# A change to a kernel

A Trainium2 kernel in raw Bass. Each change is traced through the code before it is run; then its result is given, and at the end why.

## The inputs

From the reference program:

~~~python
kernel_name = 'mk_adaln_d2_jaxref_r8_e86b7f'
~~~

The reference program's inputs, by name, type and shape:

~~~text
L0_attn_x: float32 [8, 1024, 128]
L0_attn_Wq: float32 [512, 128]
L0_attn_Wk: float32 [512, 128]
L0_attn_Wv: float32 [1024, 128]
L0_ffn_w_q: float32 [128, 2048]
L0_ffn_bn_gamma: float32 [2048]
L0_ffn_bn_beta: float32 [2048]
L0_ffn_keys: float32 [8, 32, 2, 128]
L0_ffn_down_embed: float32 [1024, 128]
L0_ffn_up_embed: float32 [1024, 128]
L0_c: float32 [8, 128]
L0_wmod: float32 [128, 768]
L1_attn_W_qkva: float32 [384, 128]
L1_attn_gamma: float32 [128]
L1_ffn_W_r: float32 [128, 128]
L1_ffn_W_k: float32 [128, 128]
L1_ffn_W_v: float32 [128, 128]
L1_ffn_mu_r: float32 [128]
L1_ffn_mu_k: float32 [128]
L1_c: float32 [8, 128]
L1_wmod: float32 [128, 768]
~~~

## The kernel

This version passes the check below. Parts that the changes do not touch are left out, as marked.

~~~python
from contextlib import ExitStack
import concourse.bass as bass
from concourse import mybir
P = 128
B, N, D = 8, 1024, 128
TB = N // P
TT = B * TB
H, R = 8, 64
G = 16
NK, TOPK = 32, 8
LAG, DEEP = 5, 8
ROW_STEPS = (3, 4, 5, 6, 7, 8, 11, 12)
# ... lines 13 to 15 left out
HALF = N // 2
# ... lines 17 to 37 left out
def build_attention(nc, x_dram, cT, wmod, w_qk, wv, xt, last_gate, ones, ident, ident_dram, half_neg, bank2, ring, obank, x_scratch):
    with ExitStack() as ctx:
# ... lines 40 to 131 left out
        def iteration_uses(b, h):
            g, last = b * H + h, b == B - 1
            more = not (last and h == H - 1)
            found = []
            for s in range(2 * TB):
                if s in ROW_STEPS and more:
                    found += [("a", g + 1, ROW_STEPS.index(s), k) for k in range(2)]
                if s in (OUT_0, OUT_1) and g > 0:
                    found += [("o", g - 1, int(s == OUT_1))]
                if s == WEIGHTS and more:
# ... lines 142 to 144 left out
                if s == MAXIMA and more:
# ... lines 146 to 185 left out
        def _(sp):
# ... lines 187 to 189 left out
            sp.dma_start(ident[:], ident_dram).then_inc(w_loaded, 16)
# ... lines 191 to 267 left out
        def _(act):
# ... lines 269 to 306 left out
            def exponentials(b, h, s):
                g, i = b * H + h, s % DEEP
                if s % 2 == 0 and (g or s >= DEEP):
                    act.wait_ge(product_done, 2 * TB * g + s - DEEP + 2)
                if g or s >= 4:
                    behind, at = step_before(s, 4)
                    act.wait_ge(low_ready, lows_done(g - behind, at))
                act.wait_ge(st_full[s % 4], 4 * g + s // 4 + 1)
                nc.scalar.activation(probs[:, s % 4, :], st[s % 4], ACT.Exp)
                nc.scalar.activation(probs_h[:, i, :], st[s % 4], ACT.Exp).then_inc(st_free[s % 4], 1)
            def body(b, first, last):
                for h in range(H):
                    more = not (last and h == H - 1)
                    for s in range(2 * TB):
                        exponentials(b, h, s)
# ... lines 322 to 325 left out
                        if s == WEIGHTS and more:
# ... lines 327 to 329 left out
                        if s == MAXIMA and more:
# ... lines 331 to 346 left out
        def _(dve):
# ... lines 348 to 426 left out
            def output_turns(link):
                last = ident[:, P - 1:P]
                diag = spread(ident[:], 1, B)
# ... lines 430 to 481 left out
            def body(b, first, last):
                for h in range(H):
                    g, more = b * H + h, not (last and h == H - 1)
                    for s in range(2 * TB):
                        if s == 1 and more and g:
# ... lines 487 to 489 left out
                        if s in ROW_STEPS and more:
                            row_maxima(b, h + 1, ROW_STEPS.index(s))
# ... lines 492 to 495 left out
                        if h == H - 1 and not last and s in (0, 3, 9, 10):
                            gated_values(b + 1, (0, 3, 9, 10).index(s))
# ... lines 498 to 515 left out
            for t in w_out:
                nc.vector.tensor_copy(t[:, D:D + 1], ident[:, P - 1:P]).then_inc(w_split, 1)
# ... lines 518 to 520 left out
            link(nc.vector.tensor_copy(ident_r[:], ident[:]))
# ... lines 522 to 542 left out
        def _(pe):
# ... lines 544 to 550 left out
            def turn_h(b, ahead):
                for k in range(2):
                    pe.wait_ge(normed_ready, 2 * (b + ahead) + k + 1)
                    at = located(b, "t", ahead, k)
                    bank = take(b, at)
                    for i in range(4):
                        mm = nc.tensor.transpose(bank[:, i * P:(i + 1) * P], x1_next[:, 4 * k + i, :], ident[:])
                    give(at, mm)
# ... lines 559 to 581 left out
            def turn_max(b, h):
                pe.wait_ge(max_ready, b * H + h + 1)
                for k in range(2):
                    at = located(b, "r", h, k)
                    bank = take(b, at)
                    for i in range(4):
                        mm = nc.tensor.matmul(bank[0:1, i * P:(i + 1) * P], row_max[:, 4 * k + i:4 * k + i + 1], ident_r[:], start=True, stop=True)
                    give(at, mm)
# ... lines 590 to 610 left out
            def outputs(b, h, half):
# ... lines 612 to 616 left out
                for j in (3, 0, 1, 2):
                    out = bank[:, 0:D + 1] if j == 3 else obank[half][:, j * (D + 1):(j + 1) * (D + 1)]
                    mm = nc.tensor.matmul(out, sums[half][:, j * P:(j + 1) * P], w_out[h % 2][:], start=True, stop=True)
                    if j == 3:
                        give(at, mm)
                mm.then_inc(o_full, 1)
            def body(b, first, last):
                for h in range(H):
                    more = not (last and h == H - 1)
                    for s in range(2 * TB):
                        scores(b, h, s)
                        if s in ROW_STEPS and more:
                            score_rows(b, h + 1, ROW_STEPS.index(s))
# ... lines 630 to 632 left out
                        if s in (OUT_0, OUT_1) and b * H + h:
                            outputs(b, h - 1, int(s == OUT_1))
                        if s == WEIGHTS and more:
                            weights_of(b, h + 1)
                        if s == WEIGHTS and h == H - 2 and not last:
                            turn_h(b, 1)
                        if s == MAXIMA and more:
# ... lines 640 to 642 left out
            def modulation():
                pe.wait_ge(wmod_loaded, 16)
                pe.wait_ge(silu_ready, 1)
                for j in range(2):
                    mm = nc.tensor.matmul(bank2[1][:, j * B:(j + 1) * B], wmod_sb[:, j * D:(j + 1) * D], silu[:, 1], start=True, stop=True)
                mm.then_inc(cols_full, 1)
                for k in range(2):
                    mm = nc.tensor.matmul(bank2[0][0:B, k * HALF:k * HALF + 3 * D], silu[:, 1], wmod_sb[:, k * 3 * D:(k + 1) * 3 * D], start=True, stop=True)
                mm.then_inc(rows_full, 1)
            modulation()
            pe.wait_ge(w_loaded, 48)
            turn_h(0, 0)
# ... lines 655 to 663 left out
            for s in range(LAG):
                product(B - 1, H - 1, step_before(s, LAG)[1])
                if s == 2:
                    outputs(B - 1, H - 1, 0)
            outputs(B - 1, H - 1, 1)
def build_product_key_table(nc, a, hc, ones, half_neg, ident, banks, wide, w_eff, sim_bias, three_ones, mean_col,
                            expert_loads, count, low_iota, high_iota, slot_iota):
    ntok = TT * P
    with ExitStack() as ctx:
# ... lines 673 to 718 left out
            nc.scalar.activation(high_iota[:], count[:, 0:8], ACT.Copy).then_inc(consts_made, 1)
            nc.scalar.activation(slot_iota[:], spread(count[:, 0:SLOTS], 2, P), ACT.Copy).then_inc(consts_made, 1)
        @block.gpsimd
        def _(pool):
            pool.wait_ge(var_ready, 1)
            nc.gpsimd.tensor_tensor(var[:, 2, :], var[:, 1, :], half_neg[:, 0:G], ALU.pow).then_inc(rstd_ready, 1)
        @block.vector
        def _(dve):
            link = Chain(dve, steps, 0)
            nc.vector.tensor_reduce(tile_sum[:], hc[:].rearrange("p t d -> p d t"), AX.X, ALU.add).then_inc(tile_sum_ready, 1)
            dve.wait_ge(sum_done, 1)
            nc.vector.tensor_scalar(mean_b[:], banks[0][:, 0:D], 1.0 / ntok, None, ALU.mult).then_inc(mean_ready, 1)
            dve.wait_ge(mean_ready, 1)
            for b in range(B):
                tiles = slice(b * TB, (b + 1) * TB)
                nc.vector.tensor_tensor(hc[:, tiles, :], hc[:, tiles, :], spread(mean_b[:], 1, TB), ALU.subtract).then_inc(hc_ready, 1)
            dve.wait_ge(sum_done, 2)
            link(nc.vector.tensor_scalar(mean_col[:], banks[1][:, 0:1], 1.0 / ntok, None, ALU.mult))
            dve.wait_ge(bias_done, 1)
            bias = wide[:, 512:1024]
            link(nc.vector.tensor_copy(sim_bias[:], bias[0:96]))
            link(nc.vector.tensor_tensor(bias_left[0:96, 0], bias[0:96], sim_bias[:], ALU.subtract))
            link(nc.vector.tensor_copy(sim_bias[32:64], bias_left[32:64, 0]))
            link(nc.vector.tensor_copy(sim_bias[64:96], bias_left[64:96, 0]))
            link(nc.vector.tensor_tensor(bias_left[64:96, 1], bias_left[64:96, 0], sim_bias[64:96], ALU.subtract))
            link(nc.vector.tensor_copy(sim_bias[64:96], bias_left[64:96, 1]))
            link(nc.vector.memset(three_ones[:], 0.0))
            for r in range(3):
                nc.vector.memset(three_ones[32 * r:32 * r + 1, :], 1.0).then_inc(ones_made, 1)
            dve.wait_ge(gram_done, 1)
            nc.vector.tensor_scalar(cov[:], banks[0][:, 0:D], 1.0 / ntok, None, ALU.mult).then_inc(cov_ready, 1)
            for k in range(4):
                groups = slice(4 * k, 4 * k + 4)
                dve.wait_ge(wc_full, k + 1)
                nc.vector.tensor_tensor(prod[:], banks[2 + k % 2][:].rearrange("p (g d) -> p g d", g=4), wqT[:, groups, :], ALU.mult).then_inc(wc_read, 1)
                dve.wait_ge(wc_read, k + 1)
                link(nc.vector.tensor_reduce(var[:, 0, groups], prod[:], AX.X, ALU.add))
            nc.vector.tensor_scalar(var[:, 1, :], var[:, 0, :], BN_EPS, None, ALU.add).then_inc(var_ready, 1)
            dve.wait_ge(rstd_ready, 1)
            link(nc.vector.tensor_tensor(var[:, 3, :], var[:, 2, :], gamma[:], ALU.mult))
            nc.vector.tensor_tensor(keys_s[:], keysT[:], spread(var[:, 3, :], 2, NK), ALU.mult).then_inc(keys_ready, 1)
            dve.wait_ge(tables_done, 1)
            link(nc.vector.tensor_copy(w_eff[:], wide[:, 0:512]))
            dve.wait_ge(consts_made, 3)
            dve.wait_ge(ones_made, 3)
        @block.tensor
        def _(pe):
            pe.wait_ge(tile_sum_ready, 1)
            nc.tensor.matmul(banks[0][:, 0:D], ones[:], tile_sum[:], start=True, stop=True).then_inc(sum_done, 1)
            nc.tensor.matmul(banks[1][:, 0:1], tile_sum[:], ones[:, 0:1], start=True, stop=True).then_inc(sum_done, 1)
            pe.wait_ge(loaded, 80)
            for g in range(G):
                mm = nc.tensor.matmul(wide[:, 512 + g * NK:512 + (g + 1) * NK], spread(beta[:, g], 1, P), keysT[:, g, :], start=True, stop=True)
            mm.then_inc(bias_done, 1)
            pe.wait_ge(mean_ready, 1)
            for t in range(TT):
                if t % TB == 0:
                    pe.wait_ge(hc_ready, t // TB + 1)
                mm = nc.tensor.matmul(banks[0][:, 0:D], hc[:, t, :], hc[:, t, :], start=(t == 0), stop=(t == TT - 1))
            mm.then_inc(gram_done, 1)
            pe.wait_ge(cov_ready, 1)
            for k in range(4):
                if k >= 2:
                    pe.wait_ge(wc_read, k - 1)
                for g in range(4):
                    mm = nc.tensor.matmul(banks[2 + k % 2][:, g * D:(g + 1) * D], wq_sb[:, 4 * k + g, :], cov[:], start=True, stop=True)
                mm.then_inc(wc_full, 1)
            pe.wait_ge(keys_ready, 1)
            for g in range(G):
                mm = nc.tensor.matmul(wide[:, g * NK:(g + 1) * NK], wqT[:, g, :], keys_s[:, g, :], start=True, stop=True)
            mm.then_inc(tables_done, 1)
PAIRS = TT // 2
# ... lines 791 to 801 stand in the diff
    with ExitStack() as ctx:
        def sb(name, shape, dt=F32):
            return ctx.enter_context(nc.sbuf_tensor(name, shape, dt))
        def sem(name):
            return ctx.enter_context(nc.semaphore(name))
        low_hot = sb("low_hot", [P, P, P], F16)
        hcT = sb("hcT", [P, 2 * P])
        hT = sb("pk_hT", [P, 2 * P])
        act_g = sb("act_g", [P, 8, 2 * P])
        z = sb("z", [P, 8, 2, P])
        sims = sb("sims", [P, 2, 2, H, NK])
        top = sb("top", [P, 2, 2 * H, TOPK])
        top_i = sb("top_i", [P, 2, 2 * H, TOPK], U16)
        cand = sb("cand", [P, 2 * H, SLOTS])
        slot_ids = sb("slot_ids", [P, SLOTS, 2 * H], F16)
        best = sb("best", [P, 2 * H, TOPK])
        best_i = sb("best_i", [P, 2, TOPK, H], U16)
        hot = sb("hot", [P, SLOTS, P], F16)
        chosen_u = sb("chosen_u", [P, 3, P], U32)
        to_turn = sb("to_turn", [P, 3, P])
        expd = sb("expd", [P, 2 * H, TOPK])
        tot = sb("tot", [P, 2, 2 * H])
        ids = sb("ids", [P, 2, P, 2], F16)
        parts = sb("parts", [P, 2, P, 2], F16)
        high_hot = sb("high_hot", [P, P, 8], F16)
        value_hot = sb("value_hot", [P, P, 2, 8], F16)
        low_less = sb("low_less", [P, P])
        codes = sb("codes", [CODES, PARTS, P], F16)
        code_ready = sem("ex_code_ready")
        codes_made = sem("ex_codes_made")
        lows_full = sem("ex_lows_full")
        lows_read = sem("ex_lows_read")
        up_gated = sb("up_gated", [P, 8, D])
        gated_ready = sem("ex_gated")
        hc_stage = sb("hc_stage", [P, 2, D])
        stage_ready = sem("ex_stage")
        x_back = sem("ex_x_back")
        turns = sem("ex_turns")
        apart = sem("ex_apart")
        steps = sem("ex_steps")
        turned_h = sem("ex_turned_h")
        hcT_ready = sem("ex_hcT")
        hT_ready = sem("ex_hT")
        sims_full = sem("ex_sims_full")
        sims_read = sem("ex_sims_read")
        less_max = sem("ex_less_max")
        exp_done = sem("ex_exp")
        split_ready = sem("ex_split")
        cast_done = sem("ex_cast")
        weights_ready = sem("ex_weights")
        turned = sem("ex_turned")
        ids_ready = sem("ex_ids")
        coarse_ready = sem("ex_coarse")
        fine_ready = sem("ex_fine")
        hots_ready = sem("ex_hots")
        g_full = sem("ex_g_full")
        g_ready = sem("ex_g_ready")
        w_full = sem("ex_w_full")
        z_ready = sem("ex_z")
        out_full = sem("ex_out_full")
        out_read = sem("ex_out_read")
        sim_bank = [banks[2], banks[3]]
        turn_bank, h_bank = banks[0], banks[1]
        block = ctx.enter_context(nc.Block())
        @block.sync
        def _(sp):
            sp.dma_start(x2[:], x_scratch).then_inc(x_back, 16)
            for dst, src in later_loads:
                sp.dma_start(dst[:], src).then_inc(x_back, 16)
            sp.wait_ge(x_back, 16 + 16 * len(later_loads))
        @block.scalar
        def _(act):
            def centred(u):
                act.wait_ge(turned_h, u + 1)
                nc.scalar.activation(hcT[:], h_bank[:, 0:2 * P], ACT.Copy).then_inc(hcT_ready, 1)
            def sims_out(u, q):
                act.wait_ge(sims_full, 2 * u + q + 1)
                nc.scalar.activation(sims[:, q].rearrange("p s h k -> p (s h k)"), sim_bank[q][:], ACT.Copy).then_inc(sims_read, 1)
            def front(u):
                centred(u)
                sims_out(u, 0)
                sims_out(u, 1)
            def uncentred(u):
                nc.scalar.activation(hT[:], h_bank[:, 0:2 * P], ACT.Identity, bias=mean_col[:]).then_inc(hT_ready, 1)
            def exponentials(u):
                act.wait_ge(less_max, u + 1)
                nc.scalar.activation(expd[:], expd[:], ACT.Exp).then_inc(exp_done, 1)
            def split_ids(u):
                act.wait_ge(split_ready, u + 1)
                if not (isinstance(u, int) and u == 0):
                    act.wait_ge(code_ready, 2 * PARTS * u)
                nc.scalar.activation(to_turn[:, 0:2, :], chosen_u[:, 1:3, :], ACT.Copy).then_inc(cast_done, 1)
                nc.scalar.activation(low_less[:], chosen_u[:, 1, :], ACT.Copy, bias=-127.0).then_inc(cast_done, 1)
            def turned_ids(u):
                act.wait_ge(turned, u + 1)
                nc.scalar.activation(ids[:, 0, 0:OWN], spread(turn_bank[:, 0:OWN], 2, 2), ACT.Copy).then_inc(ids_ready, 1)
                nc.scalar.activation(ids[:, 1], spread(turn_bank[:, 128:256], 2, 2), ACT.Copy).then_inc(ids_ready, 1)
                nc.scalar.activation(parts[:, 0], spread(turn_bank[:, 256:384], 2, 2), ACT.Copy, scale=W_SCALE).then_inc(coarse_ready, 1)
            def activations(u, k):
                act.wait_ge(g_full, 2 * u + k + 1)
                nc.scalar.activation(act_g[:, 4 * k:4 * k + 4, :], wide[k][:].rearrange("p (e t) -> p e t", e=4),
                                     ACT.Gelu_apprx_tanh).then_inc(g_ready, 1)
            def lows(u, begin, end):
                for j in range(begin, end):
                    if j == 0 and not (isinstance(u, int) and u == 0):
                        act.wait_ge(w_full, 4 * u)
                    act.wait_ge(lows_full, BLOCKS * u + j + 1)
                    first = OWN + 4 * j
                    nc.scalar.activation(low_hot[:, first:first + 4, :], sim_bank[j % 2][:].rearrange("p (t m) -> p t m", t=4), ACT.Relu).then_inc(lows_read, 1)
            def middle(u, more):
                lows(u, 0, GELU_AT[0])
                activations(u, 0)
                lows(u, *GELU_AT)
# ... lines 915 to 921 stand in the diff
            nc.scalar.sem_inc(out_read, 1)
            front(0)
            uncentred(0)
            exponentials(0)
            front(1)
# ... lines 927 to 933 stand in the diff
                sims_out(u + 2, 0)
                split_ids(u + 1)
                turned_ids(u + 1)
# ... lines 937 to 949 stand in the diff
            x_top, y_top = top[:, 0], top[:, 1]
            x_id, y_id = (top_i[:, s].rearrange("p g k -> p k g") for s in range(2))
            def front(u, base):
                link = Chain(dve, steps, base)
                dve.wait_ge(sims_read, 2 * u + 2)
                nc.vector.sem_inc(apart, 1)
                for q in range(2):
                    for s in range(2):
                        for h in range(H):
                            last = nc.vector.max(top[:, s, q * H + h, :], sims[:, q, s, h, :])
                link(last)
                nc.vector.sem_inc(apart, 1)
                for q in range(2):
                    for s in range(2):
                        for h in range(H):
                            nc.vector.max_index(top_i[:, s, q * H + h, :], top[:, s, q * H + h, :], sims[:, q, s, h, :])
                nc.vector.tensor_tensor(cand[:, :, 0:8], spread(x_top[:, :, 0], 2, 8), y_top, ALU.add)
                nc.vector.tensor_tensor(cand[:, :, 8:12], spread(x_top[:, :, 1], 2, 4), y_top[:, :, 0:4], ALU.add)
                nc.vector.tensor_tensor(cand[:, :, 12:16].rearrange("p g (a b) -> p g a b", a=2), spread(x_top[:, :, 2:4], 3, 2), spread(y_top[:, :, 0:2], 2, 2), ALU.add)
                link(nc.vector.tensor_tensor(cand[:, :, 16:20], x_top[:, :, 4:8], spread(y_top[:, :, 0], 2, 4), ALU.add))
                nc.vector.sem_inc(apart, 1)
                for g in range(2 * H):
                    nc.vector.max(best[:, g, :], cand[:, g, :])
                for at, a, n in ((0, 0, 8), (8, 1, 4), (12, 2, 2), (14, 3, 2)):
                    nc.vector.scalar_tensor_tensor(slot_ids[:, at:at + n, :], spread(x_id[:, a, :], 1, n), float(NK), y_id[:, 0:n, :], ALU.mult, ALU.add)
                link(nc.vector.scalar_tensor_tensor(slot_ids[:, 16:20, :], x_id[:, 4:8, :], float(NK), spread(y_id[:, 0, :], 1, 4), ALU.mult, ALU.add))
                nc.vector.tensor_tensor(expd[:], best[:], spread(best[:, :, 0], 2, TOPK), ALU.subtract).then_inc(less_max, 1)
                nc.vector.sem_inc(apart, 1)
                for g in range(2 * H):
                    last = nc.vector.max_index(best_i[:, g // H, :, g % H], best[:, g, :], cand[:, g, :])
                link(last)
                link(nc.vector.tensor_tensor(hot[:], spread(best_i[:].rearrange("p q k h -> p (q k h)"), 1, SLOTS), slot_iota[:], ALU.is_equal))
                hot4 = hot[:].rearrange("p s (q k h) -> p (s q) k h", q=2, k=TOPK)
                link(nc.vector.tensor_tensor(hot4, hot4, spread(slot_ids[:].rearrange("p s (q h) -> p (s q) h", q=2), 2, TOPK), ALU.mult))
                dve.wait_ge(exp_done, u + 1)
                nc.vector.sem_inc(apart, 1)
                nc.vector.tensor_reduce(tot[:, 0, :], expd[:], AX.X, ALU.add).then_inc(steps, 1)
                link.n += 1
                link(nc.vector.tensor_tensor(hot[:, 0:10], hot[:, 0:10], hot[:, 10:20], ALU.add))
                nc.vector.reciprocal(tot[:, 1, :], tot[:, 0, :]).then_inc(steps, 1)
                link.n += 1
                link(nc.vector.tensor_tensor(hot[:, 0:5], hot[:, 0:5], hot[:, 5:10], ALU.add))
                link(nc.vector.tensor_tensor(hot[:, 0:2], hot[:, 0:2], hot[:, 2:4], ALU.add))
                link(nc.vector.tensor_tensor(hot[:, 0], hot[:, 0], hot[:, 1], ALU.add))
                link(nc.vector.tensor_tensor(chosen_u[:, 0, :], hot[:, 0], hot[:, 4], ALU.add))
                nc.vector.tensor_scalar(chosen_u[:, 1, :], chosen_u[:, 0, :], 127, None, ALU.bitwise_and).then_inc(steps, 1)
                link.n += 1
                nc.vector.tensor_scalar(chosen_u[:, 2, :], chosen_u[:, 0, :], 7, None, ALU.logical_shift_right).then_inc(split_ready, 1)
                nc.vector.tensor_tensor(to_turn[:, 2, :].rearrange("p (q k h) -> p q h k", q=2, k=TOPK), expd[:].rearrange("p (q h) k -> p q h k", q=2),
                                        spread(tot[:, 1, :].rearrange("p (q h) -> p q h", q=2), 3, TOPK), ALU.mult).then_inc(weights_ready, 1)
                return link.n
            def one_hots(u, base):
                link = Chain(dve, steps, base)
                dve.wait_ge(ids_ready, 2 * u + 1)
                nc.vector.tensor_tensor(low_hot[:, 0:OWN].rearrange("p t (m j) -> p t m j", j=2), spread(ids[:, 0, 0:OWN], 2, P // 2),
                                        spread(low_iota[:].rearrange("p (m j) -> p m j", j=2), 1, OWN), ALU.is_equal).then_inc(hots_ready, 1)
                dve.wait_ge(ids_ready, 2 * u + 2)
                nc.vector.tensor_tensor(high_hot[:].rearrange("p t (m j) -> p t m j", j=2), spread(ids[:, 1], 2, 4),
                                        spread(high_iota[:].rearrange("p (m j) -> p m j", j=2), 1, P), ALU.is_equal).then_inc(steps, 1)
                link.n += 1
                dve.wait_ge(coarse_ready, u + 1)
                nc.vector.scalar_tensor_tensor(parts[:, 1], spread(turn_bank[:, 256:384], 2, 2), W_SCALE, parts[:, 0], ALU.mult, ALU.subtract).then_inc(fine_ready, 1)
                dve.wait_ge(fine_ready, u + 1)
                dve.wait_ge(steps, base + link.n)
                for part in range(2):
                    last = nc.vector.tensor_tensor(value_hot[:, :, part, :].rearrange("p t (m j) -> p t m j", j=2),
                                                   high_hot[:].rearrange("p t (m j) -> p t m j", j=2), spread(parts[:, part], 2, 4), ALU.mult)
                last.then_inc(hots_ready, 1)
                return link.n
            def weigh(u):
                dve.wait_ge(g_ready, 2 * u + 2)
                for k in range(2):
                    tok = slice(64 * k, 64 * k + 64)
                    dve.wait_ge(w_full, 4 * u + 2 * k + 2)
                    for q in range(2):
                        w = wide[q][:, 512 * k:512 * k + 512].rearrange("p (t e) -> p e t", e=8)
                        nc.vector.tensor_tensor(z[:, :, q, tok], w, act_g[:, :, q * P + 64 * k:q * P + 64 * k + 64], ALU.mult).then_inc(z_ready, 1)
            n_front = front(0, 0)
            n_all = n_front + STEPS_HOTS
            with dve.Fori(0, PAIRS - 1) as u:
                base = u * n_all + n_front
                n = one_hots(u, base)
                assert n == STEPS_HOTS, n
                assert front(u + 1, base + n) == n_front
                weigh(u)
            one_hots(PAIRS - 1, (PAIRS - 1) * n_all + n_front)
            weigh(PAIRS - 1)
        @block.tensor
        def _(pe):
            def turn_h(u):
                if not (isinstance(u, int) and u == 0):
                    pe.wait_ge(hT_ready, u)
                for q in range(2):
                    src = hc[:, 2 * u + q, :] if isinstance(u, int) else hc_stage[:, q, :]
                    mm = nc.tensor.transpose(h_bank[:, q * P:(q + 1) * P], src, ident[:])
                mm.then_inc(turned_h, 1)
            def similarities(u, q):
                if q == 0:
                    pe.wait_ge(hcT_ready, u + 1)
                    if not (isinstance(u, int) and u == 0):
                        pe.wait_ge(sims_read, 2 * u)
                nc.tensor.matmul(sim_bank[q][:], hcT[:, q * P:(q + 1) * P], w_eff[:], start=True, stop=False)
                nc.tensor.matmul(sim_bank[q][:], three_ones[:], sim_bias[:], start=False, stop=True).then_inc(sims_full, 1)
            def low_square(u, j):
                if j < 2:
                    later = isinstance(u, int) and u == PAIRS - 1
                    pe.wait_ge(sims_read, 2 * u + (2 if later else 4))
                if j >= 2:
                    pe.wait_ge(lows_read, BLOCKS * u + j - 1)
                elif not (isinstance(u, int) and u == 0):
                    pe.wait_ge(lows_read, BLOCKS * u)
                part, at = j // (SHARE // 4), j % (SHARE // 4)
                if at == 0:
                    pe.wait_ge(code_ready, 2 * PARTS * u + 2 * part + 2)
                nc.tensor.matmul(sim_bank[j % 2][:], codes[:, part, :], hot_rule[:, 512 * at:512 * at + 512], start=True, stop=True).then_inc(lows_full, 1)
            def activations(u):
                pe.wait_ge(hT_ready, u + 1)
                if not (isinstance(u, int) and u == 0):
                    pe.wait_ge(z_ready, 4 * u)
                for e in range(8):
                    mm = nc.tensor.matmul(wide[e // 4][:, e % 4 * 2 * P:(e % 4 + 1) * 2 * P], downT[:, e * P:(e + 1) * P], hT[:], start=True, stop=True)
                    if e % 4 == 3:
                        mm.then_inc(g_full, 1)
                    if 1 <= e < 5:
                        low_square(u, e - 1)
                low_square(u, 4)
                low_square(u, 5)
            def turn(u):
                pe.wait_ge(weights_ready, u + 1)
                pe.wait_ge(cast_done, 2 * u + 1)
                if not (isinstance(u, int) and u == 0):
                    pe.wait_ge(out_read, u)
# ... lines 1082 to 1095 stand in the diff
                            mm = nc.tensor.matmul(wide[q][:, 8 * t:8 * t + 8], low_hot[rows, t, :], value_hot[rows, t, part, :],
# ... lines 1097 to 1143 stand in the diff
                pool.wait_ge(turned_h, u + 1)
                nc.gpsimd.sem_inc(turns, 1)
                nc.gpsimd.tensor_copy(hc_stage[:], hc[:, bass.ds(2 * u + 2, 2), :]).then_inc(stage_ready, 1)
                pool.wait_ge(stage_ready, u)
            def gate_up(b):
                gate = gate0[:, bass.ds(b, 1), :].rearrange("p o d -> p (o d)")
                nc.gpsimd.tensor_tensor(up_gated[:], up[:], spread(gate, 1, 8), ALU.mult).then_inc(gated_ready, 4)
                pool.wait_ge(gated_ready, 4 * b + 4)
            def rows_of_codes(u):
                pool.wait_ge(cast_done, 2 * u + 2)
                for part in range(PARTS):
                    if not (isinstance(u, int) and u == 0):
                        pool.wait_ge(lows_full, BLOCKS * u - BLOCKS + (part + 1) * (SHARE // 4))
                    nc.gpsimd.sem_inc(turns, 1)
                    some = slice(OWN + SHARE * part, OWN + SHARE * part + SHARE)
                    nc.gpsimd.tensor_tensor(codes[0:SHARE, part, :], to_turn[some, 0, :], low_less[some, :], ALU.mult).then_inc(code_ready, 1)
                    pool.wait_ge(code_ready, 2 * PARTS * u + 2 * part + 1)
                    nc.gpsimd.sem_inc(turns, 1)
                    nc.gpsimd.tensor_copy(codes[SHARE:2 * SHARE, part, :], to_turn[some, 0, :]).then_inc(code_ready, 1)
                    pool.wait_ge(code_ready, 2 * PARTS * u + 2 * part + 2)
            nc.gpsimd.memset(codes[:], 1.0).then_inc(codes_made, 1)
            pool.wait_ge(codes_made, 1)
            gate_up(0)
            stage(1)
            rows_of_codes(0)
            with pool.Fori(0, B - 1) as b:
                for i in range(4):
                    stage(4 * b + 2 + i)
                    rows_of_codes(4 * b + 1 + i)
                pool.wait_ge(out_full, 4 * b + 4)
                gate_up(b + 1)
            stage(PAIRS - 2)
            for u in range(PAIRS - 3, PAIRS):
                rows_of_codes(u)
def build_second_layer(nc, x2, c_sb, wmod, w_qkva, w_rkv, cols, ident, half_neg, ring, obank, wide, out):
    with ExitStack() as ctx:
        def sb(name, shape, dt=F32):
            return ctx.enter_context(nc.sbuf_tensor(name, shape, dt))
        def sem(name):
            return ctx.enter_context(nc.semaphore(name))
        silu = sb("l1_silu", [P, 2, B])
        silu_rows = sb("l1_silu_rows", [P, B, P])
        mod_rows = sb("l1_mod_rows", [P, B, 2, D])
        mod_cols = sb("l1_mod_cols", [P, 4, B])
        gate_tmp = sb("l1_gate_tmp", [P, 2, 2, B])
        gamma_s = sb("l1_gamma", [P, 1])
        w_now = sb("w_now", [P, 2, D])
        w_prev = sb("w_prev", [P, 2, D])
        moments = sb("l1_moments", [P, 2, TB, 6])
        mean_var = sb("l1_mean_var", [P, 2, TB, 2])
        var = sb("l1_var", [P, 2, TB])
        rstd = sb("l1_rstd", [P, 2, TB])
        shift = sb("l1_shift", [P, 2, TB])
        squares = sb("l1_squares", [P, TB])
        floored = sb("l1_floored", [P, TB])
        r_norm = sb("l1_r_norm", [P, TB])
        h = sb("l1_h", [P, TB, D])
        unit = sb("l1_unit", [P, TB, D])
        mixed = sb("l1_mixed", [P, TB, D])
        xnT = sb("xnT", [P, N])
        decay = sb("decay", [P, N])
        scanned = sb("scanned", [P, N])
        y = sb("y", [P, N])
        shifted = sb("shifted", [P, N + 1])
        rgate = sb("rgate", [P, N])
        kact = sb("kact", [P, N])
        sig_done = sem("l1_sig")
        silu_ready = sem("l1_silu_ready")
        silu_rows_ready = sem("l1_silu_rows_ready")
        rows_full = sem("l1_rows_full")
        cols_full = sem("l1_cols_full")
# ... lines 1215 to 1263 left out
        def _(sp):
            for b in range(B):
                for k in range(2):
                    sp.wait_ge(x_ready, 2 * b + k + 1)
                    sp.dma_start(out[:, some(b, k), :], x2[:, some(b, k), :]).then_inc(stored, 16)
# ... lines 1269 to 1288 left out
        def _(act):
# ... lines 1290 to 1297 left out
            def normed(b):
                act.wait_ge(shift1_ready, b + 1)
                for t in range(TB):
                    last = nc.scalar.activation(h[:, t], x2[:, b * TB + t], ACT.Identity, bias=shift[:, 0, t:t + 1], scale=rstd[:, 0, t:t + 1])
# ... lines 1302 to 1322 left out
            def mix_normed(b):
                act.wait_ge(shift2_ready, b + 1)
                for t in range(TB):
                    made = nc.scalar.activation(mixed[:, t], x2[:, b * TB + t], ACT.Identity, bias=shift[:, 1, t:t + 1], scale=rstd[:, 1, t:t + 1])
# ... lines 1327 to 1369 left out
        def _(dve):
# ... lines 1371 to 1373 left out
            def moments_of(which, b):
                for t in range(TB):
                    last = nc.vector.bn_stats(moments[:, which, t], x2[:, b * TB + t])
# ... lines 1377 to 1406 left out
            def add_scanned(b, k):
                dve.wait_ge(y_back, 2 * b + k + 1)
                nc.vector.tensor_tensor(x2[:, some(b, k)], x2[:, some(b, k)], ring[k][:].rearrange("p (t d) -> p t d", t=4), ALU.add).then_inc(x_scanned, 1)
# ... lines 1410 to 1420 left out
            def add_mixed(b, k):
                dve.wait_ge(rv_back, 2 * b + k + 1)
                nc.vector.tensor_tensor(x2[:, some(b, k)], x2[:, some(b, k)], obank[k][:].rearrange("p (t d) -> p t d", t=4), ALU.add).then_inc(x_ready, 1)
# ... lines 1424 to 1481 left out
        def _(pe):
            def turn(bank, src):
                for i in range(4):
                    mm = nc.tensor.transpose(bank[:, i * P:(i + 1) * P], src(i), ident[:])
                return mm
            def modulation():
                pe.wait_ge(silu_ready, 1)
                for j in range(4):
                    mm = nc.tensor.matmul(wide[0][:, j * B:(j + 1) * B], wmod[:, (2 + j) * D:(3 + j) * D], silu[:, 1], start=True, stop=True)
                mm.then_inc(cols_full, 1)
                pe.wait_ge(silu_rows_ready, 1)
                for n, bank in enumerate([ring[0], ring[1], obank[0], obank[1]]):
                    for i in range(2):
                        mm = nc.tensor.matmul(bank[:, i * 2 * D:(i + 1) * 2 * D], silu_rows[:, 2 * n + i], wmod[:, 0:2 * D], start=True, stop=True)
                    mm.then_inc(rows_full, 1)
            def turn_units(b):
                for k in range(2):
# ... lines 1499 to 1501 left out
                    turn(ring[k], lambda i: unit[:, 4 * k + i]).then_inc(turned, 1)
# ... lines 1503 to 1510 left out
            def turn_y(b, k):
                pe.wait_ge(y_ready, 2 * b + k + 1)
                turn(ring[k], lambda i: y[:, (4 * k + i) * P:(4 * k + i + 1) * P]).then_inc(y_back, 1)
            def turn_mixed(b):
                for k in range(2):
# ... lines 1516 to 1518 left out
                    turn(obank[k], lambda i: mixed[:, 4 * k + i]).then_inc(mix_turned, 1)
# ... lines 1520 to 1535 left out
            def turn_rv(b, k):
                pe.wait_ge(rv_ready, 2 * b + k + 1)
                turn(obank[k], lambda i: rgate[:, (4 * k + i) * P:(4 * k + i + 1) * P]).then_inc(rv_back, 1)
# ... lines 1539 to 1565 left out
def build(nc, args, out):
    with ExitStack() as ctx:
        def sb(name, shape, dt=F32):
            return ctx.enter_context(nc.sbuf_tensor(name, shape, dt))
        bank2 = [ctx.enter_context(nc.psum_tensor(f"bank2_{i}", [P, N], F32)) for i in range(2)]
# ... lines 1571 to 1574 left out
        ident = sb("ident_sb", [P, P])
# ... lines 1576 to 1582 left out
        build_attention(nc, args["x"], args["c0"], args["wmod0"], args["w_qk"], args["wv"], xt, gate0, ones, ident, args["ident"], half_neg,
                        bank2, ring, obank, out)
        x2 = sb("x2", [P, TT, D])
# ... lines 1586 to 1591 left out
        with ExitStack() as experts:
# ... lines 1593 to 1601 left out
            build_product_key_table(nc, args, xt, ones, half_neg, ident, banks, bank2[0], w_eff, sim_bias, three_ones, mean_col,
                                    loads, count, low_iota, high_iota, slot_iota)
            build_experts(nc, x2, out, xt, ident, ones, banks, bank2, w_eff, sim_bias, three_ones, mean_col, low_iota, high_iota, slot_iota, downT, up, hot_rule,
                          gate0, later_loads)
        build_second_layer(nc, x2, c1, wmod1, w_qkva, w_rkv, cols, ident, half_neg, ring, obank, bank2, out)
# ... lines 1607 to 1614 left out
def kernel(**inputs):
# ... lines 1616 to 1620 left out
    lay = {
# ... lines 1622 to 1639 left out
        "ident": np.eye(128, dtype=np.float32),
# ... lines 1641 to 1652 left out
~~~

## The check

Each version is built for the chip and then run in the instruction-level simulator with its race detector on. The run must end, and the outputs must be finite and agree with the reference within bounds. A version can fail by a data race, a semaphore race, a deadlock, NaN or inf, wrong values, a read of memory that it has not written, or a refusal by the build. The simulator fills memory that was never written with NaN and refuses most reads of bytes that still belong to an earlier tile.

## Change 1, to the kernel above

~~~diff
--- before.py
+++ after.py
@@ -791,11 +791,10 @@
 STEPS_HOTS = 1
 SHARE = 32
 CODES = 3 * SHARE + 1
-OWN = 64
+OWN = 32
 PARTS = (P - OWN) // SHARE
 BLOCKS = PARTS * SHARE // 4
-BETWEEN = ((0, 3), (0, 7), (1, 1), (1, 3), (1, 5), (1, 7))
-GELU_AT, SUMS_AT, NEXT_AT = (4, 6), 12, 12
+GELU_AT = (4, 6)
 SLOTS = 20
 W_SCALE = 32768.0
 def build_experts(nc, x2, x_scratch, hc, ident, ones, banks, wide, w_eff, sim_bias, three_ones, mean_col, low_iota, high_iota, slot_iota, downT, up, hot_rule, gate0, later_loads):
@@ -915,7 +914,7 @@
                 activations(u, 1)
                 if more:
                     uncentred(u + 1)
-                lows(u, GELU_AT[1], SUMS_AT)
+                lows(u, GELU_AT[1], BLOCKS)
             def back(u):
                 act.wait_ge(out_full, u + 1)
                 nc.scalar.activation(x2[:, bass.ds(2 * u, 2), :], turn_bank[:, 0:256].rearrange("p (q d) -> p q d", q=2), ACT.Copy).then_inc(out_read, 1)
@@ -927,7 +926,6 @@
             split_ids(0)
             turned_ids(0)
             middle(0, True)
-            lows(0, SUMS_AT, BLOCKS)
             with act.Fori(0, PAIRS - 2) as u:
                 exponentials(u + 1)
                 centred(u + 2)
@@ -937,13 +935,11 @@
                 sims_out(u + 2, 1)
                 middle(u + 1, True)
                 back(u)
-                lows(u + 1, SUMS_AT, BLOCKS)
-            exponentials(PAIRS - 1)
+                exponentials(PAIRS - 1)
             split_ids(PAIRS - 1)
             turned_ids(PAIRS - 1)
             middle(PAIRS - 1, False)
             back(PAIRS - 2)
-            lows(PAIRS - 1, SUMS_AT, BLOCKS)
             back(PAIRS - 1)
         @block.vector
         def _(dve):
@@ -1082,14 +1078,38 @@
                 for s in range(3):
                     mm = nc.tensor.transpose(turn_bank[:, s * P:(s + 1) * P], to_turn[:, s, :], ident[:])
                 mm.then_inc(turned, 1)
-            def expert_weights(u):
+            def combine_step(u, n):
+                if n == 0:
+                    pe.wait_ge(z_ready, 4 * u + 4)
+                    pe.wait_ge(gated_ready, u + 1)
+                    if isinstance(u, int) and u == PAIRS - 1:
+                        pe.wait_ge(out_read, u + 1)
+                    else:
+                        pe.wait_ge(coarse_ready, u + 2)
+                        pe.wait_ge(fine_ready, u + 2)
+                q, e = n // 9, n % 9 - 1
+                out = turn_bank[:, q * D:(q + 1) * D]
+                if e < 0:
+                    nc.tensor.matmul(out, ident[:], x2[:, 2 * u + q, :], start=True, stop=False)
+                else:
+                    mm = nc.tensor.matmul(out, z[:, e, q, :], up_gated[:, e, :], start=False, stop=(e == 7))
+                if n == 17:
+                    mm.then_inc(out_full, 1)
+            def expert_weights(u, outputs):
+                for n in range(9):
+                    if outputs:
+                        combine_step(u - 1, n)
+                    if n % 2 == 1:
+                        low_square(u, GELU_AT[1] + n // 2)
                 pe.wait_ge(hots_ready, 2 * u + 2)
                 pe.wait_ge(g_ready, 2 * u + 2)
                 for t in range(P):
-                    if t % 8 == 0 and NEXT_AT + t // 8 < BLOCKS:
-                        low_square(u, NEXT_AT + t // 8)
-                    if t >= OWN and t % 16 == 0:
-                        pe.wait_ge(lows_read, BLOCKS * u + (t - OWN + 16) // 4)
+                    if t % 7 == 0 and t < 63 and outputs:
+                        combine_step(u - 1, 9 + t // 7)
+                    if t % 4 == 1 and GELU_AT[1] + 4 + t // 4 < BLOCKS:
+                        low_square(u, GELU_AT[1] + 4 + t // 4)
+                    if t >= OWN and t % 8 == 0:
+                        pe.wait_ge(lows_read, BLOCKS * u + (t - OWN + 8) // 4)
                     for part in range(2):
                         for q in range(2):
                             rows = slice(64 * q, 64 * q + 64)
@@ -1097,47 +1117,33 @@
                                                   start=(part == 0), stop=(part == 1))
                             if t % 64 == 63 and part == 1:
                                 mm.then_inc(w_full, 1)
-            def combine(u):
-                pe.wait_ge(z_ready, 4 * u + 4)
-                if not (isinstance(u, int) and u == PAIRS - 1):
-                    pe.wait_ge(coarse_ready, u + 2)
-                    pe.wait_ge(fine_ready, u + 2)
-                else:
-                    pe.wait_ge(out_read, u + 1)
-                pe.wait_ge(gated_ready, u + 1)
-                more = not (isinstance(u, int) and u == PAIRS - 1)
-                for q in range(2):
-                    nc.tensor.matmul(turn_bank[:, q * D:(q + 1) * D], ident[:], x2[:, 2 * u + q, :], start=True, stop=False)
-                    for e in range(8):
-                        mm = nc.tensor.matmul(turn_bank[:, q * D:(q + 1) * D], z[:, e, q, :], up_gated[:, e, :], start=False, stop=(e == 7))
-                        if q == 1 and e == 7:
-                            mm.then_inc(out_full, 1)
-                        if more and (q, e) in BETWEEN:
-                            low_square(u + 1, GELU_AT[1] + BETWEEN.index((q, e)))
             for u in range(2):
                 turn_h(u)
                 similarities(u, 0)
                 similarities(u, 1)
             turn(0)
             activations(0)
-            for j in range(GELU_AT[1], NEXT_AT):
-                low_square(0, j)
             pe.wait_ge(x_back, 16 + 16 * len(later_loads))
-            with pe.Fori(0, PAIRS - 2) as u:
-                expert_weights(u)
+            expert_weights(0, False)
+            turn_h(2)
+            similarities(2, 0)
+            turn(1)
+            similarities(2, 1)
+            activations(1)
+            with pe.Fori(1, PAIRS - 2) as u:
+                expert_weights(u, True)
                 pe.wait_ge(stage_ready, u + 1)
                 turn_h(u + 2)
                 similarities(u + 2, 0)
                 turn(u + 1)
                 similarities(u + 2, 1)
                 activations(u + 1)
-                combine(u)
-            expert_weights(PAIRS - 2)
+            expert_weights(PAIRS - 2, True)
             turn(PAIRS - 1)
             activations(PAIRS - 1)
-            combine(PAIRS - 2)
-            expert_weights(PAIRS - 1)
-            combine(PAIRS - 1)
+            expert_weights(PAIRS - 1, True)
+            for n in range(18):
+                combine_step(PAIRS - 1, n)
         @block.gpsimd
         def _(pool):
             def stage(u):
~~~

### Trace

1. Hunks in order.
 - Constants: OWN goes from 64 to 32. `PARTS = (P - OWN) // SHARE` becomes 3 and `BLOCKS` becomes 24. BETWEEN, SUMS_AT and NEXT_AT go; `GELU_AT = (4, 6)` stays.
 - ACT `middle`: the last `lows` call now runs to BLOCKS (sim_bank, low_hot, lows_full, lows_read).
 - ACT before the loop: `lows(0, SUMS_AT, BLOCKS)` is removed.
 - ACT loop and tail: two trailing `lows` calls are removed, and `exponentials(PAIRS - 1)` gets four more spaces of indentation (less_max, exp_done, expd).
 - PE: `combine` is split into `combine_step`, spread over `expert_weights` (turn_bank, z, up_gated, x2, out_full); low_square positions and the lows_read waits change.
 - PE driver: the first trip is peeled, and the loop becomes `Fori(1, PAIRS - 2)`.

2. Names. Does anything printed still read BETWEEN, SUMS_AT or NEXT_AT? Every printed use is on a minus line. That closes it for the shown code.

3. Code rows. Parts 0, 1, 2 take partitions 32:64, 64:96, 96:128 of to_turn and low_less, and `codes` has PARTS = 3. Pool adds 6 to code_ready per u, and `low_square` waits for 6u + 2·part + 2. With `j // 8`, j = 0..23 gives parts 0..2. `lows_full >= 24(u-1) + 8(part+1)` guards each rewrite. The counts agree.

4. Block coverage. `activations` issues j = 0..3 in the e loop, then 4 and 5. `expert_weights` with n = 1, 3, 5, 7 issues 6..9. Then `t % 4 == 1` issues 10 + t // 4: t = 1 gives 10, and t = 53 gives 23. All 24 are issued once, in order. ACT takes 0..3, 4..5, then 6..23: the same order.

5. Do the low_hot reads wait long enough? Block j writes tokens 32+4j to 35+4j. At t = 32 the wait is 24u + 2, covering 32..39. At t = 120 it is 24u + 24, and block 23 was issued at t = 53. Tokens below 32 come from `low_hot[:, 0:OWN]` on DVE under hots_ready. Correct.

6. Peeled trip on PE. `turn_h(2)` with an int reads hc[:, 4+q] directly and waits hT_ready >= 2; ACT reaches that in `middle(0, True)` through `uncentred(1)`. `similarities(2, 0)` overwrites sim_bank only after PE has waited lows_read >= 24 at t = 120. `stage(1)` still copies hc 4:6, unused; the loop at u = 1 waits stage_ready >= 2 for hc 6:8, which `stage(2)` makes. The indices match.

7. Does the delayed combine race with z or turn_bank? Steps 9..17 fall at t = 0, 7, ..., 56, before the t = 63 matmul that raises w_full. `weigh(u)` writes z only after w_full >= 4u + 2. The Trainium skill's TensorE page states that MATMULs start and complete in program order, so the combine reads of z(u-1) finish first. For turn_bank, `combine_step(0, 0)` waits coarse_ready >= 2 and fine_ready >= 2, which come after the reads of turn(1). `turn(2)` waits out_read >= 2, which `back(0)` supplies after the initial sem_inc. No overlap here.

8. up_gated. Pool waits out_full >= 4b + 4 before `gate_up(b + 1)`. combine(4b+3) runs inside expert_weights(4b+4), which needs rows_of_codes(4b+4): issued at i = 3, before that wait. No cycle from this.

9. ACT order, new code. Prologue: front(0), uncentred(0), exponentials(0), front(1), split and turned ids, middle(0, True). Loop at u = 0: exponentials(1), centred(2), sims_out(2, 0), split_ids(1), turned_ids(1), sims_out(2, 1), middle(1, True), back(0), and then, at loop indentation, `exponentials(PAIRS - 1)`.
 PAIRS = TT // 2 = 64 // 2 = 32, so this is exponentials(31): `act.wait_ge(less_max, u + 1)` becomes less_max >= 32.

10. Can less_max reach 32 while ACT stands there? Only DVE's `front` raises it, once per call. DVE has done front(0) and front(1), whose exps ACT supplied. front(2) waits sims_read >= 6; ACT has given 2 + 2 + 2 = 6, so it passes and less_max can become 3. Later, front(2) executes `dve.wait_ge(exp_done, u + 1)` with value 3. exp_done has increments only from exponentials(0) and exponentials(1), so it is 2. exponentials(2) is the first instruction group of ACT's next trip, behind the wait for 32. less_max stays at most 3.

11. Could another engine release it? Printed code gives less_max no other increment, and exp_done comes only from ACT's Exp. PE, after expert_weights(1) and its turn_h(3), similarities(3, 0), goes to turn(2), which needs weights_ready >= 3; that is issued after DVE's exp_done wait, so PE stops too. ACT, DVE and PE wait on each other for ever.

12. Does ACT get as far as this wait? back(0) needs out_full >= 1, from combine_step(0, 17) at t = 56 of expert_weights(1). That needs z_ready >= 4 (weigh(0) after w_full 4 and g_ready 2), gated_ready >= 1 (gate_up(0) adds 4) and fine_ready >= 2 (one_hots(1) on DVE). All are reachable. If ACT stalled earlier it would still be a hang.

13. Weighing. The reworked PE schedule, block counts and bank hand-overs hold up in the printed lines, with no race found ahead of the stall. The indentation of `exponentials(PAIRS - 1)` puts a wait for 32 into the first trip, where at most 3 can be reached on any schedule. The forecast is a deadlock, certain on every ordering.

Verdict before the run: it deadlocks (chance of passing: 2 in 100).

### Result

The version deadlocked.

~~~text
DeadlockException: Deadlock detected!
simulate(): machine quiescent with 6 timeline(s) still parked — deadlock:
  Core 0: ACT waits for DVE, DVE waits for ACT.
  The program has branches, so an instruction said to be still to come may never run.
  Core 0: ACT is stuck at I-27371 (Activation, kernel.py:887): ex_less_max (Sem187) is 3 and must be >= 32. DVE I-27710 (TensorTensor, kernel.py:972) adds 1 on each pass of its loop, and DVE is stuck in that loop at I-27742.
  Core 0: DVE is stuck at I-27742 (EventSemaphore, just before kernel.py:982): ex_exp (Sem188) is 2 and must be >= 3. ACT I-27221 (Activation, kernel.py:887) adds 1 on each pass of its loop, and ACT is stuck in that loop at I-27371; 1 more instruction would add to it.
  Core 0: PL is stuck at I-32648 (FusedRegOps, just before kernel.py:1165): ex_cast (Sem190) is 4 and must be >= 6. ACT I-27238 (Activation, kernel.py:892) adds 1 on each pass of its loop, and ACT is stuck in that loop at I-27371; 3 more instructions would add to it.
  Core 0: SP is stuck at I-30789 (EventSemaphore, just before kernel.py:1274): barrier_Pool_Activation_PE_DVE_SP_release (Sem97) is 0 and must be >= 1. PL I-30792 (EventSemaphore, just before kernel.py:1280) would add 4, but comes 120 instructions after I-32648, where PL is stuck; 1 more instruction would add to it.
  Core 0: PE is stuck at I-29129 (RegisterAlu, just before kernel.py:1047): ex_hcT (Sem183) is 3 and must be >= 4. ACT I-27225 (Activation, kernel.py:875) adds 1 on each pass of its loop, and ACT is stuck in that loop at I-27371.
~~~

## Trying a fix

Steps 9 to 11 found this fault. ACT at I-27371 is the mis-indented `exponentials(PAIRS - 1)`, with `ex_less_max` 3 against 32; DVE at I-27742 has `ex_exp` 2 against 3. PE, PL and SP wait behind them. The call must follow the loop, as the tail of that sequence.

~~~diff
--- before.py
+++ after.py
@@ -936,5 +936,5 @@
                 middle(u + 1, True)
                 back(u)
-                exponentials(PAIRS - 1)
+            exponentials(PAIRS - 1)
             split_ids(PAIRS - 1)
             turned_ids(PAIRS - 1)
~~~

Once the call stands after the loop, each pass of ACT runs one Exp group and the tail adds the last, so `exp_done` reaches 32 as DVE needs. The 24 blocks per pair, the peeled trip and the delayed combine then run in full for the first time. Recounted, `out_read` reaches 32 before the last combine and Pool's `out_full` waits are met. The risk left is a race or a left-out line that the stall hid. Chance of passing: 90 in 100.

The patched version passed the check.

The run confirms that moving the call past the loop cures the fault. It adds no order and gives up no part of the change. The forecast errs in "the peeled trip and the delayed combine then run in full for the first time": PE had already passed the peeled trip and `expert_weights(1, True)` before it stopped. The simulator's pass shows no fault in the new PE schedule, but the patched version was not run on a chip.

## Why change 1 failed

A wait inside a loop must be reachable on every trip that executes it, the first included, from increments that do not themselves stand behind that wait. ACT's order supplies one Exp group per trip, and DVE's `front` needs each group before it can raise `less_max` for the next. Before the change `exponentials(PAIRS - 1)` stood after the loop, so its wait came only once the loop had run every earlier group.

On a chip (not run) the same semaphore cycle would hang. The code's increments and waits settle this, and the Trainium skill's page on debugging hangs lists unsatisfiable semaphore waits as a cause of hangs.

The trace in hindsight. Steps 9 and 10 decided it, and they hold.

Step 11 is false in where PE stops: "goes to turn(2), which needs weights_ready >= 3". PE does not get that far. `similarities(3, 0)` comes first and executes `pe.wait_ge(hcT_ready, u + 1)` with value 4. Only centred 0, 1 and 2 have run, so hcT_ready is 3. The step's last sentence, that ACT, DVE and PE wait on each other, is also too wide: the cycle is between ACT and DVE, and PE is only held up behind ACT. That cycle is unaffected.

The patched version keeps the new PE schedule and block counts, so the simulator raised no objection to what steps 3 to 8 accepted. That settles nothing about the chip.

To carry over. When a change edits a software-pipelined loop and its tail, check which statements are indented inside the loop. Evaluate any wait with a constant trip number, such as `PAIRS - 1`, on the first trip against the increments that can have happened by then.
